# A change to a kernel

A Trainium2 kernel in Tile. Each change is traced through the code before it is run; then its result is given, and at the end why.

## The inputs

From the reference program:

~~~python
kernel_name = 'mk_cond_seq_d4_seqx_r2_1ec00c'
~~~

The reference program's inputs, by name, type and shape:

~~~text
x: float32 [8, 512, 512]
condB_dt: float32 [8]
itok_B_34_63: int32 [8]
fside_Bx16xSxS_0: float32 [8, 16, 512, 512]
itok_B_0_7: int32 [8]
condB_safetyscore: float32 [8]
mask_Bx1xSxS_bk0: bool [8, 1, 512, 512]
L0_cond_A_grid: float32 [2, 512, 512]
L0_cond_B_grid: float32 [3, 512, 512]
L1_cond_W_ada: float32 [512, 1024]
L1_cond_b_ada: float32 [1024]
L1_cond_Wq: float32 [512, 512]
L1_cond_bq: float32 [512]
L1_cond_Wk: float32 [512, 512]
L1_cond_bk: float32 [512]
L1_cond_Wv: float32 [512, 512]
L1_cond_bv: float32 [512]
L1_cond_Wo: float32 [512, 512]
L1_cond_bo: float32 [512]
L1_cond_W1: float32 [512, 2048]
L1_cond_b1: float32 [2048]
L1_cond_W2: float32 [2048, 512]
L1_cond_b2: float32 [512]
L1_cond_g2: float32 [512]
L1_cond_beta2: float32 [512]
L2_cond_Wi: float32 [8, 512, 2048]
L2_cond_bi: float32 [8, 2048]
L2_cond_Wo: float32 [8, 2048, 512]
L2_cond_bo: float32 [8, 512]
L2_cond_gamma: float32 [8, 512]
L2_cond_beta: float32 [8, 512]
L3_cond_U: float32 [512, 32]
L3_cond_V: float32 [512, 32]
L3_cond_safety_bias: float32 [512]
L3_cond_gate_w1: float32 [128, 512]
L3_cond_gate_b1: float32 [128]
L3_cond_gate_w2: float32 [1, 128]
L3_cond_gate_b2: float32 [1]
L3_cond_resp_w: float32 [512, 32]
L3_cond_resp_b: float32 [512]
~~~

## The kernel

This version passes the check below. Parts that the changes do not touch are left out, as marked.

~~~python
import math
from contextlib import ExitStack
import numpy as np
import concourse.bass as bass
import concourse.tile as tile
from concourse import mybir
from concourse.masks import make_identity
from concourse._compat import with_exitstack
F32 = mybir.dt.float32
BF16 = mybir.dt.bfloat16
I32 = mybir.dt.int32
U8 = mybir.dt.uint8
# ... lines 13 to 15 left out
PSUM = bass.MemoryType.PSUM
NB = 8
S = 512
D = 512
P = 128
R = 4
NH = 16
HD = 32
FF = 2048
NJ = FF // P
KC = D // P
RK = 32
NEG = -1.0e30
QSCALE = 1.0 / math.sqrt(HD)
LN_EPS = 1e-5
LN_EPS2 = 1e-12
GS_EPS = 1e-8
@with_exitstack
def fused_kernel(ctx: ExitStack, tc: tile.TileContext, a: dict):
    nc = tc.nc
    const = ctx.enter_context(tc.tile_pool(name="const", bufs=1))
    small = ctx.enter_context(tc.tile_pool(name="small", bufs=4))
    xp = ctx.enter_context(tc.tile_pool(name="xp", bufs=1))
    ident = const.tile([P, P], F32, name="ident")
    make_identity(nc, ident)
    mhalf = const.tile([P, R], F32, name="mhalf")
    nc.gpsimd.memset(mhalf, -0.5)
    phalf = const.tile([P, 1], F32, name="phalf")
    nc.gpsimd.memset(phalf, 0.5)
    sc1 = const.tile([P, KC, NB], F32, name="sc1")
    shift = const.tile([P, KC, NB], F32, name="shift")
    eidx = const.tile([1, NB], I32, name="eidx")
    nc.sync.dma_start(eidx, a["eidx"][None, :])
    sigs = const.tile([P, NB], F32, name="sigs")
    nc.sync.dma_start(sigs, a["safety"][None, :].to_broadcast([P, NB]))
    nc.scalar.activation(sigs, sigs, AF.Sigmoid)
    xt = [xp.tile([P, R, D], F32, name=f"x{b}", tag=f"x{b}") for b in range(NB)]
    def rstd_of(var, eps, n, tag):
        v = small.tile([P, n], F32, name=f"{tag}_v", tag=f"{tag}_v")
        nc.vector.tensor_scalar(v, var, eps, None, ALU.add)
        r = small.tile([P, n], F32, name=f"{tag}_r", tag=f"{tag}_r")
# ... lines 57 to 71 stand in the diff
        nc.sync.dma_start(wada, a["W_ada"].rearrange("(k p) m -> p k m", p=P))
        ti = ep.tile([P, NB], I32, name="ti")
        nc.scalar.dma_start(ti, a["tok"][None, :].to_broadcast([P, NB]))
        freq = ep.tile([P, 2], F32, name="freq")
        nc.scalar.dma_start(freq, a["c_freq"])
        bada = ep.tile([P, 2 * KC], F32, name="bada")
        nc.scalar.dma_start(bada, a["b_ada"])
        tf = ep.tile([P, NB], F32, name="tf")
        nc.vector.tensor_copy(tf, ti)
        nc.vector.tensor_scalar(tf, tf, 40.0, None, ALU.mult)
        ang = ep.tile([P, 2, NB], F32, name="ang")
        for c in range(2):
            nc.vector.tensor_scalar(ang[:, c, :], tf, freq[:, c : c + 1], None, ALU.mult)
        kk = ep.tile([P, 2, NB], F32, name="kk")
        magic = 12582912.0
        nc.vector.tensor_scalar(kk, ang, 1.0 / (2.0 * math.pi), magic, ALU.mult, ALU.add)
        nc.vector.tensor_scalar(kk, kk, magic, None, ALU.subtract)
# ... lines 89 to 95 left out
        sc = ep.tile([P, KC, NB], F32, name="sc")
        nc.scalar.activation(sc[:, 0:2, :], ang, AF.Sin)
        neg = ep.tile([P, 2, NB], F32, name="neg")
# ... lines 99 to 103 left out
        pe = eps_.tile([P, 2 * KC, NB], F32, name="pe")
        for m in range(2 * KC):
            for k in range(KC):
                nc.tensor.matmul(
                    pe[:, m, :], lhsT=wada[:, k, m * P : (m + 1) * P], rhs=sc[:, k, :],
                    start=(k == 0), stop=(k == KC - 1),
                )
        for m in range(KC):
# ... lines 112 to 121 stand in the diff
        cp = ctx.enter_context(tc.tile_pool(name="coef", bufs=1))
        ihalf = cp.tile([P, P], F32, name="ihalf")
        nc.gpsimd.tensor_scalar_mul(ihalf, ident, 0.5)
        inhalf = cp.tile([P, P], F32, name="inhalf")
        nc.gpsimd.tensor_scalar_mul(inhalf, ident, -0.5)
# ... lines 127 to 133 left out
        nc.scalar.dma_start(gw, a["c_ghost"].to_broadcast([P, 16]))
        dth = cp.tile([P, NB], F32, name="dth")
        nc.scalar.dma_start(dth, a["dt"][None, :].to_broadcast([P, NB]))
        nc.vector.tensor_scalar(dth, dth, 0.5, None, ALU.mult)
        xe = cp.tile([2 * NB, D], F32, name="xe")
        def load_halo(t, src):
            nc.sync.dma_start(t[:, 1 : R + 1, :], src.rearrange("(p r) j -> p r j", r=R))
            nc.gpsimd.dma_start(
                t[1:P, 0, :], src[0 : S - R, :].rearrange("(p r) j -> p r j", r=R)[:, R - 1, :]
            )
            nc.gpsimd.dma_start(
                t[0 : P - 1, R + 1, :], src[R:S, :].rearrange("(p r) j -> p r j", r=R)[:, 0, :]
            )
            nc.scalar.dma_start(t[0:1, 0, :], src[0:1, :])
            nc.scalar.dma_start(t[P - 1 : P, R + 1, :], src[S - 1 : S, :])
        def ghost_q(q, rows, tag):
            n = q.shape[0]
            d = small.tile([n, rows, 2], F32, name=f"{tag}_d", tag=f"{tag}_d")
            nc.vector.tensor_tensor(d, q[:, :, 1:513:511], q[:, :, 2:512:509], ALU.subtract)
# ... lines 153 to 155 left out
        def ghost_ab(ga, gb, rows, tag):
            n = ga.shape[0]
            t = small.tile([n, 2, rows, 8], F32, name=f"{tag}_g", tag=f"{tag}_g")
            for i, (u, v) in enumerate(
                ((ga[:, :, 1:5], gb[:, :, 0:4]), (gb[:, :, 508:512], ga[:, :, 509:513]))
            ):
                for k, w in enumerate((u, v)):
                    o = 8 * i + 4 * k
                    nc.vector.tensor_tensor(
                        t[:, i, :, 4 * k : 4 * k + 4],
                        w,
                        gw[:n, None, o : o + 4].to_broadcast([n, rows, 4]),
# ... lines 168 to 171 left out
        with tc.tile_pool(name="raw", bufs=1) as rp:
# ... lines 173 to 175 left out
            b1 = rp.tile([P, R, D], F32, name="b1")
# ... lines 177 to 187 left out
        with tc.tile_pool(name="edge", bufs=1) as gp:
# ... lines 189 to 208 left out
            pp = gp.tile([n, 3, D], F32, name="pp")
# ... lines 210 to 225 left out
            nc.vector.tensor_tensor(s1, ec[:, 11, :], ec[:, 10, :], ALU.subtract)
# ... lines 227 to 230 left out
            nc.vector.tensor_tensor(acc, acc, ga[:, 0, 1:513], ALU.subtract)
            nc.vector.tensor_tensor(acc, acc, gb[:, 0, 0:512], ALU.subtract)
            nc.vector.scalar_tensor_tensor(xe, acc, dte, fe[:, 0, :], ALU.mult, ALU.add)
            nc.vector.tensor_scalar(xe, xe, 0.0, None, ALU.max)
        wp = ctx.enter_context(tc.tile_pool(name="l0", bufs=1))
        ps = ctx.enter_context(tc.tile_pool(name="l0_ps", bufs=2, space=PSUM))
        for b in range(NB):
            f = wp.tile([P, R + 2, D], F32, name=f"f_{b}", tag="f", bufs=2)
            load_halo(f, a["x"][b])
            fc = f[:, 1 : R + 1, :]
            acc = [ps.tile([P, D], F32, name=f"l0_{b}_{r}", tag=f"l0_{r}") for r in range(R)]
            def add(w, rows, first=False, last=False):
                for r in range(R):
                    nc.tensor.matmul(acc[r], lhsT=w, rhs=rows(r), start=first, stop=last)
            q = wp.tile([P, R + 2, 514], F32, name=f"q_{b}", tag="q")
            nc.vector.tensor_tensor(q[:, :, 1:513], b2, f, ALU.mult)
            ghost_q(q, R + 2, "q")
            t = wp.tile([P, R + 2, D], F32, name=f"t_{b}", tag="t")
            nc.vector.tensor_tensor(t, q[:, :, 2:514], q[:, :, 0:512], ALU.subtract)
            add(inhalf, lambda r: t[:, r, :], first=True)
            add(ihalf, lambda r: t[:, r + 2, :])
            for k, (coef, rows) in enumerate(
                ((ce, f[:, 0:R, :]), (cg, f[:, 2 : R + 2, :]), (cc, fc))
            ):
                e = wp.tile([P, R, D], F32, name=f"e_{b}_{k}", tag="e", bufs=2)
                nc.vector.tensor_tensor(e, coef, rows, ALU.mult)
                add(ident, lambda r: e[:, r, :])
            ga = wp.tile([P, R, 513], F32, name=f"ga_{b}", tag="ga")
            gb = wp.tile([P, R, 513], F32, name=f"gb_{b}", tag="gb")
# ... lines 260 to 262 left out
            add(ident, lambda r: ga[:, r, 0:512])
            add(ident, lambda r: gb[:, r, 1:513], last=True)
            x = xt[b]
            for r in range(R):
                nc.vector.scalar_tensor_tensor(
                    x[:, r, :], acc[r], dth[:, b : b + 1], fc[:, r, :], ALU.mult, ALU.add
                )
# ... lines 270 to 277 stand in the diff
        pp = ctx.enter_context(tc.tile_pool(name="ap", bufs=2))
        ps = ctx.enter_context(tc.tile_pool(name="a_ps", bufs=1, space=PSUM))
        pin = tc.keep_in_program_order
        def mm(out, lhsT, rhs, start, stop):
            pin(nc.tensor.matmul(out, lhsT=lhsT, rhs=rhs, start=start, stop=stop))
        def tp(out, src):
# ... lines 284 to 290 stand in the diff
        nc.scalar.dma_start(bqk[:, 1, :], a["bk"])
        bvc = wp.tile([P, KC], F32, name="bvc")
# ... lines 293 to 299 stand in the diff
            mm(pb, bvr[:, k, :], w["Wo"][:, k, :], k == 0, k == KC - 1)
        nc.vector.tensor_tensor(bo, pb, bo, ALU.add)
        mask, x1s, qs, ks, vs, cts = {}, {}, {}, {}, {}, {}
        def load_mask(b, r):
            mu = pp.tile([P, S], U8, name=f"mu_{b}_{r}", tag="mu", bufs=2)
            nc.sync.dma_start(mu, a["mask"][b, 0].rearrange("(p r) k -> r p k", r=R)[r])
            m = pp.tile([P, S], BF16, name=f"mk_{b}_{r}", tag=f"mk{r}", bufs=1)
            pin(nc.scalar.activation(m, mu, AF.Copy, scale=NEG))
            mask[b, r] = m
        def x1_in(b, c):
# ... lines 310 to 316 stand in the diff
                pin(nc.scalar.activation(tv, tr, AF.Identity, bias=h, scale=g))
            else:
                pin(nc.vector.tensor_scalar(tv, tr, g, h, ALU.mult, ALU.add))
            x1s[b, c] = t
        def x1_back(b, r):
            tr = ps.tile([P, KC, P], F32, name=f"xb_{b}_{r}", tag="tr", bufs=2)
            for c in range(KC):
                tp(tr[:, c, :], x1s[b, c][:, r::R])
            pin(
                nc.vector.tensor_tensor(
                    xt[b][:, r, :], tr.rearrange("p c f -> p (c f)"), bo, ALU.add
# ... lines 328 to 334 left out
        def q_block(b, c):
            pr = ps.tile([P, S], F32, name=f"pq_{b}_{c}", tag="m")
# ... lines 337 to 341 left out
            t = pp.tile([P, S], F32, name=f"qt_{b}_{c}", tag="qt")
            pin(
# ... lines 344 to 349 left out
        def k_block(b, c):
            pr = ps.tile([P, S], F32, name=f"pk_{b}_{c}", tag="m")
# ... lines 352 to 356 left out
            t = pp.tile([P, S], F32, name=f"kt_{b}_{c}", tag="kt")
            pin(nc.scalar.activation(t, pr, AF.Identity, bias=bqk[:, 1, c : c + 1]))
            ks[b, c] = t
        def v_block(b, m):
            pr = ps.tile([P, D], F32, name=f"pv_{b}_{m}", tag="m")
            half = block(
                pr,
                lambda k: x1s[b, k][:, m * P : (m + 1) * P],
                lambda k: w["Wv"][:, k, :],
# ... lines 366 to 372 stand in the diff
            o = ps.tile([P, D], F32, name=f"o_{b}_{r}", tag="m")
            half = block(
                o, lambda k: cts[b, k][:, r * P : (r + 1) * P], lambda k: w["Wo"][:, k, :]
            )
# ... lines 377 to 382 stand in the diff
            if t in (0, 4, 8):
                jobs.append(q_block(b, t // 4 + 1))
            elif t in (1, 5, 9):
                jobs.append(k_block(b, t // 4 + 1))
            elif t in (2, 3, 6, 7):
                if b:
                    jobs.append(o_block(b - 1, (2, 3, 6, 7).index(t)))
            elif n < NB:
                if t == 11:
                    jobs.append(q_block(n, 0))
                elif t == 13:
                    jobs.append(k_block(n, 0))
                else:
                    jobs.append(v_block(n, (10, 12, 14, 15).index(t)))
            if n < NB:
                if t == 9:
                    jobs.append(x1_in(n, c) for c in range(KC))
                if t in (11, 12, 13, 14):
# ... lines 401 to 406 stand in the diff
        pts, ctxs = {}, {}
        def load_bias(b, c, r):
            for u in range(2):
                hp = 2 * c + u
                bt = pp.tile([P, 2, S], F32, name=f"bt_{b}_{r}_{hp}", tag="bt", bufs=8)
                nc.sync.dma_start(
                    bt,
                    a["bias"][b, 2 * hp : 2 * hp + 2].rearrange("h (p r) k -> r p h k", r=R)[r],
                )
                bias[b, c, r, u] = bt
        def add_mask(b, c, r):
            for u in range(2):
                bt = bias[b, c, r, u]
                pin(
                    nc.gpsimd.tensor_tensor(
                        bt, bt, mask[b, r][:, None, :].to_broadcast([P, 2, S]), ALU.add
                    )
                )
        def scores(b, c, r):
            for i in range(4):
                s = ps.tile([P, S], F32, name=f"s_{b}_{c}_{r}_{i}", tag=f"s{i}")
# ... lines 428 to 433 left out
            sums[b, c, r] = pp.tile([P, 4], F32, name=f"sums_{b}_{c}_{r}", tag="sums", bufs=8)
        def softmax(b, c, r, u):
            bt = bias[b, c, r, u]
            for i in range(2):
                h = 2 * u + i
                mn = small.tile([P, 1], F32, name=f"mn_{b}_{c}_{r}_{h}", tag=f"mn{h}")
                pin(
# ... lines 441 to 444 left out
                pin(
                    nc.scalar.activation(
                        bt[:, i, :], bt[:, i, :], AF.Exp, bias=mn, scale=-1.0,
                        accum_out=sums[b, c, r][:, h : h + 1],
                    )
                )
        def turned(b, c, r, u):
            bt = bias.pop((b, c, r, u))
            for i in range(2):
# ... lines 454 to 459 left out
                tr = ps.tile([P, KC, P], F32, name=f"tr_{b}_{c}_{r}_{h}", tag="tr", bufs=2)
# ... lines 461 to 468 left out
                ctxs[b, c] = ps.tile([P, R, P], F32, name=f"ctx_{b}_{c}", tag="ctx")
# ... lines 470 to 479 left out
        def inverse(b, c, r):
            rs = small.tile([P, 4], F32, name=f"rs_{b}_{c}_{r}", tag="rs")
            pin(nc.vector.reciprocal(rs, sums.pop((b, c, r))))
            rw = pp.tile([P, 4, HD], F32, name=f"rw_{b}_{c}_{r}", tag="rw", bufs=4)
            pin(nc.scalar.copy(rw, rs[:, :, None].to_broadcast([P, 4, HD])))
            sums["w", b, c, r] = rw
        def divide(b, c):
            rb = ps.tile([P, R, P], F32, name=f"rb_{b}_{c}", tag="tr", bufs=2)
            for r in range(R):
                tp(rb[:, r, :], sums.pop(("w", b, c, r)).rearrange("p h d -> p (h d)"))
            rbs = pp.tile([P, S], F32, name=f"rbs_{b}_{c}", tag="rbs", bufs=1)
            pin(nc.scalar.copy(rbs, rb.rearrange("f r p -> f (r p)")))
            ct = pp.tile([P, S], F32, name=f"ct_{b}_{c}", tag="ct", bufs=5)
            pin(
                nc.vector.tensor_tensor(
                    ct, ctxs.pop((b, c)).rearrange("f r p -> f (r p)"), rbs, ALU.mult
# ... lines 496 to 498 left out
        def drain(jobs):
            for _ in jobs:
                pass
        units = [(b, c, r) for b in range(NB) for c in range(KC) for r in range(R)]
# ... lines 503 to 517 left out
        for i in range(n + 2):
            now = units[i] if i < n else None
            old = units[i - 1] if 1 <= i <= n else None
            two = units[i - 2] if i >= 2 else None
            jobs = fill(now[0], 4 * now[1] + now[2]) if now else iter(())
# ... lines 523 to 525 left out
            for u in range(2):
                if old:
                    turned(*old, u)
                if now:
                    softmax(*now, u)
                next(jobs, None)
            drain(jobs)
            if pair and two[2] == R - 1:
                divide(two[0], two[1])
            if old:
# ... lines 536 to 596 stand in the diff
            nc.vector.tensor_scalar(d, d, GS_EPS, None, ALU.add)
            r = small.tile([n, 1], F32, name="gs_r", tag="gs_r")
# ... lines 599 to 627 stand in the diff
                nc.tensor.transpose(tr[:, c, :], qm[:, c * P : (c + 1) * P], ident[:n, :n])
            qd = ap.tile([P, KC, n], F32, name="qd", tag="qd", bufs=1)
            nc.vector.tensor_copy(qd, tr)
            pg = ps.tile([RK, RK], F32, name="pg", tag="tr")
            for c in range(KC):
                nc.tensor.matmul(
                    pg, lhsT=qd[:, c, RK:n], rhs=qd[:, c, RK:n], start=(c == 0), stop=(c == KC - 1)
                )
            g = ap.tile([RK, RK], F32, name="gram", tag="gram", bufs=1)
            nc.vector.tensor_copy(g, pg)
            ph = ps.tile([RK, RK], F32, name="ph", tag="tr")
            nc.tensor.matmul(ph, lhsT=g, rhs=qm[0:RK, 0:RK], start=True, stop=True)
            h = ap.tile([RK, RK], F32, name="hmat", tag="hmat", bufs=1)
            nc.vector.tensor_copy(h, ph)
            pw = ps.tile([P, KC, RK], F32, name="pw", tag="tr")
            for c in range(KC):
                nc.tensor.matmul(
# ... lines 645 to 696 stand in the diff
        nc.scalar.dma_start(gb1, a["gb1"])
        gw2c = wp.tile([P, 1], F32, name="gw2c")
        nc.scalar.dma_start(gw2c, a["gw2T"])
        gw2 = wp.tile([P, P], F32, name="gw2")
# ... lines 701 to 776 stand in the diff
            nc.vector.tensor_scalar(h1, h1, 0.0, None, ALU.max)
            pz = ps.tile([P, 1], F32, name=f"pz_{b}", tag="tr")
            nc.tensor.matmul(pz, lhsT=gw2, rhs=h1, start=True, stop=True)
# ... lines 780 to 821 stand in the diff
    sel = np.zeros((2 * RK, RK, 2 * RK), np.float32)
    below = np.zeros((2 * RK, RK), np.float32)
    for i in range(RK):
        sel[i, i, :RK] = 1.0
        sel[RK + i, i, RK:] = 1.0
        below[i + 1 : RK, i] = -1.0
        below[RK + i + 1 :, i] = -1.0
    wa, wb = [3.5, -4.5, 2.5, -0.5], [0.5, -1.5, 1.5, -0.5]
    return {
        "c_freq": f.astype(np.float32).reshape(2, P).T,
        "c_sel": sel,
        "c_below": below,
        "c_ghost": np.array([wa + wb + wa[::-1] + wb[::-1]], np.float32),
        "c_sign": np.array([[1.0]] * NB + [[-1.0]] * NB, np.float32),
    }
def lay_out(i):
# ... lines 838 to 841 left out
    for A_, B_ in ((A, B), (A[:, ::-1], B[:, ::-1])):
        sides.append(np.concatenate([A_[0, :3], B_[0, :4], B_[2, :3], A_[1, :1], B_[1, :1]]))
    arrays = {
# ... lines 845 to 847 left out
        "bias": i["fside_Bx16xSxS_0"],
        "eidx": i["itok_B_0_7"],
# ... lines 850 to 853 left out
        "edge_f": np.concatenate([x[:, :4], x[:, : S - 5 : -1]]),
# ... lines 855 to 859 left out
        "b1": columns(i["L1_cond_b1"]),
        "g2": columns(i["L1_cond_g2"]),
        "beta2": columns(i["L1_cond_beta2"]),
        "Wi": i["L2_cond_Wi"],
        "bi": i["L2_cond_bi"].reshape(8, NJ, P).transpose(0, 2, 1),
        "Wo_e": i["L2_cond_Wo"],
        "bo_e": i["L2_cond_bo"],
        "gamma": i["L2_cond_gamma"],
# ... lines 868 to 896 left out
~~~

## The check

Each version is built for the chip and then run in the instruction-level simulator with its race detector on. The run must end, and the outputs must be finite and agree with the reference within bounds. A version can fail by a data race, a semaphore race, a deadlock, NaN or inf, wrong values, a read of memory that it has not written, or a refusal by the build. The simulator fills memory that was never written with NaN and refuses most reads of bytes that still belong to an earlier tile. Tile gives a tile its slot at its first write; tiles of one tag take their slots in the order in which the code first writes them, while other ready work may be reordered; a deadlock over slots is found when the kernel is built.

## Change 1, to the kernel above

~~~diff
--- before.py
+++ after.py
@@ -57,15 +57,16 @@
         nc.gpsimd.tensor_tensor(r, v, mhalf[:, :n], ALU.pow)
         return r
     def layernorm(dst, src, eps, tag):
-        st = small.tile([P, R, 6], F32, name=f"{tag}_st", tag=f"{tag}_st")
-        mv = small.tile([P, R, 2], F32, name=f"{tag}_mv", tag=f"{tag}_mv")
-        for r in range(R):
-            nc.vector.bn_stats(st[:, r, :], src[:, r, :])
+        n = len(src)
+        st = small.tile([P, n, 6], F32, name=f"{tag}_st", tag=f"{tag}_st")
+        mv = small.tile([P, n, 2], F32, name=f"{tag}_mv", tag=f"{tag}_mv")
+        for r in range(n):
+            nc.vector.bn_stats(st[:, r, :], src[r])
             nc.vector.bn_aggr(mv[:, r, :], st[:, r, :])
-        rs = rstd_of(mv[:, :, 1], eps, R, tag)
-        for r in range(R):
+        rs = rstd_of(mv[:, :, 1], eps, n, tag)
+        for r in range(n):
             nc.vector.tensor_scalar(
-                dst[:, r, :], src[:, r, :], mv[:, r, 0:1], rs[:, r : r + 1], ALU.subtract, ALU.mult
+                dst[r], src[r], mv[:, r, 0:1], rs[:, r : r + 1], ALU.subtract, ALU.mult
             )
     with tc.tile_pool(name="emb", bufs=1) as ep, tc.tile_pool(name="emb_ps", bufs=1, space=PSUM) as eps_:
         wada = ep.tile([P, KC, 2 * D], F32, name="wada")
@@ -112,10 +113,19 @@
             nc.vector.tensor_scalar(sc1[:, m, :], pe[:, m, :], bada[:, m : m + 1], 1.0, ALU.add, ALU.add)
             nc.vector.tensor_scalar(shift[:, m, :], pe[:, KC + m, :], bada[:, KC + m : KC + m + 1], None, ALU.add)
     grid_stage(tc, a, const, small, xt, layernorm, ident)
-    attention_stage(tc, a, small, xt, ident, sc1, shift)
+    io = ctx.enter_context(tc.tile_pool(name="io", bufs=1))
+    g2 = const.tile([P, 2, KC], F32, name="g2")
+    nc.scalar.dma_start(g2[:, 0, :], a["g2"])
+    nc.scalar.dma_start(g2[:, 1, :], a["beta2"])
     wl3 = const.tile([P, KC, RK], F32, name="wl3")
-    ffn_stage(tc, a, small, xt, ident, layernorm, phalf, wl3)
-    expert_stage(tc, a, const, small, xt, ident, eidx, sigs, layernorm, wl3)
+    first = attention_stage(tc, a, small, xt, ident, sc1, shift, io, g2, mhalf)
+    mlp_stage(tc, a, small, io, xt, ident, eidx, sigs, layernorm, phalf, wl3, g2, first)
+def w8(pool, name):
+    return pool.tile([P, KC, D], F32, name=name, tag="w8", bufs=4)
+def load_w1(nc, t, a, g):
+    nc.sync.dma_start(t, a["W1"].rearrange("(k p) f -> p k f", p=P)[:, :, g * D : (g + 1) * D])
+def load_w2(nc, t, a, g):
+    nc.sync.dma_start(t, a["W2"][g * D : (g + 1) * D, :].rearrange("(j p) d -> p j d", p=P))
 def grid_stage(tc, a, const, small, xt, layernorm, ident):
     nc = tc.nc
     with ExitStack() as ctx:
@@ -270,8 +280,9 @@
             nc.scalar.activation(x, x, AF.Relu)
             nc.sync.dma_start(x[0:1, 0, :], xe[b : b + 1, :])
             nc.sync.dma_start(x[P - 1 : P, R - 1, :], xe[NB + b : NB + b + 1, :])
-            layernorm(x, x, LN_EPS, "ln0")
-def attention_stage(tc, a, small, xt, ident, sc1, shift):
+            rows = [x[:, r, :] for r in range(R)]
+            layernorm(rows, rows, LN_EPS, "ln0")
+def attention_stage(tc, a, small, xt, ident, sc1, shift, io, g2, mhalf):
     nc = tc.nc
     with ExitStack() as ctx:
         wp = ctx.enter_context(tc.tile_pool(name="aw", bufs=1))
@@ -284,7 +295,7 @@
             pin(nc.tensor.transpose(out, src, ident))
         w = {}
         for n in ("Wq", "Wk", "Wv", "Wo"):
-            w[n] = wp.tile([P, KC, D], F32, name=n)
+            w[n] = w8(io, n)
             nc.sync.dma_start(w[n], a[n].rearrange("(k p) m -> p k m", p=P))
         bqk = wp.tile([P, 2, KC], F32, name="bqk")
         nc.scalar.dma_start(bqk[:, 0, :], a["bq"])
@@ -293,7 +304,7 @@
         nc.scalar.dma_start(bvc, a["bv"].rearrange("(k p) -> p k", p=P))
         bo = wp.tile([P, D], F32, name="bo")
         nc.scalar.dma_start(bo, a["bo"][None, :].to_broadcast([P, D]))
-        bvr = pp.tile([P, KC, P], F32, name="bvr", tag="v0", bufs=2)
+        bvr = io.tile([P, KC, P], F32, name="bvr", tag="v0", bufs=2)
         nc.vector.tensor_copy(bvr, bvc[:, :, None].to_broadcast([P, KC, P]))
         pb = ps.tile([P, D], F32, name="pb", tag="m")
         for k in range(KC):
@@ -310,7 +321,7 @@
             tr = ps.tile([P, R, P], F32, name=f"xtr_{b}_{c}", tag="tr", bufs=2)
             for r in range(R):
                 tp(tr[:, r, :], xt[b][:, r, c * P : (c + 1) * P])
-            t = pp.tile([P, S], F32, name=f"x1_{b}_{c}", tag="x1", bufs=4)
+            t = io.tile([P, S], F32, name=f"x1_{b}_{c}", tag="x1", bufs=4)
             tv = t.rearrange("f (p r) -> f r p", r=R)
             g, h = sc1[:, c, b : b + 1], shift[:, c, b : b + 1]
             if c % 2 == 0:
@@ -366,7 +377,7 @@
             )
             yield half(0)
             yield half(1)
-            t = pp.tile([P, D], F32, name=f"v_{b}_{m}", tag=f"v{m}")
+            t = io.tile([P, D], F32, name=f"v_{b}_{m}", tag=f"v{m}", bufs=2)
             pin(nc.scalar.copy(t, pr))
             vs[b, m] = t
         def o_block(b, r):
@@ -377,6 +388,42 @@
             yield half(0)
             yield half(1)
             pin(nc.vector.tensor_tensor(xt[b][:, r, :], o, xt[b][:, r, :], ALU.add))
+        head, h0, hT0 = {}, {}, {}
+        def head_weights():
+            for n in ("w1_0", "w2_0", "w1_1"):
+                head[n] = w8(io, n)
+                (load_w1 if n[1] == "1" else load_w2)(nc, head[n], a, int(n[3]))
+        def head_stats():
+            st = small.tile([P, R, 6], F32, name="h0_st", tag="h0_st", bufs=1)
+            mv = small.tile([P, R, 2], F32, name="h0_mv", tag="h0_mv", bufs=1)
+            for r in range(R):
+                pin(nc.vector.bn_stats(st[:, r, :], xt[0][:, r, :]))
+                pin(nc.vector.bn_aggr(mv[:, r, :], st[:, r, :]))
+            v = small.tile([P, R], F32, name="h0_v", tag="h0_v", bufs=1)
+            pin(nc.vector.tensor_scalar(v, mv[:, :, 1], LN_EPS, None, ALU.add))
+            rs = small.tile([P, R], F32, name="h0_r", tag="h0_r", bufs=1)
+            pin(nc.gpsimd.tensor_tensor(rs, v, mhalf, ALU.pow))
+            head["mv"], head["rs"] = mv, rs
+        def head_norm(r):
+            mv, rs = head["mv"], head["rs"]
+            h0[r] = io.tile([P, D], F32, name=f"h0_{r}", tag="x1", bufs=4)
+            pin(
+                nc.vector.tensor_scalar(
+                    h0[r], xt[0][:, r, :], mv[:, r, 0:1], rs[:, r : r + 1],
+                    ALU.subtract, ALU.mult,
+                )
+            )
+        def head_turn(c):
+            hT0[c] = io.tile([P, S], F32, name=f"hT0_{c}", tag=f"v{c}", bufs=2)
+            tr = ps.tile([P, R, P], F32, name=f"h0tr_{c}", tag="tr", bufs=2)
+            for r in range(R):
+                tp(tr[:, r, :], h0[r][:, c * P : (c + 1) * P])
+            pin(
+                nc.vector.tensor_scalar(
+                    hT0[c], tr.rearrange("f r p -> f (r p)"), g2[:, 0, c : c + 1],
+                    g2[:, 1, c : c + 1], ALU.mult, ALU.add,
+                )
+            )
         def fill(b, t):
             n = b + 1
             jobs = []
@@ -401,6 +448,12 @@
                     jobs.append(x1_back(n, t - 11) for _ in range(1))
                 if t >= 12:
                     jobs.append(load_mask(n, t - 12) for _ in range(1))
+            elif t == 8:
+                jobs.append(head_stats() for _ in range(1))
+            elif t == 10:
+                jobs.append(head_norm(r) for r in range(R))
+            elif t >= 12:
+                jobs.append(head_turn(t - 12) for _ in range(1))
             for j in jobs:
                 yield from j
         bias, ss, sums = {}, {}, {}
@@ -536,61 +589,74 @@
                 inverse(*old)
             if i + 3 < n:
                 load_bias(*units[i + 3])
+            if now == (NB - 1, 0, 2):
+                head_weights()
             if i + 2 < n:
                 add_mask(*units[i + 2])
             if i + 1 < n:
                 scores(*units[i + 1])
         for r in range(R):
             drain(o_block(NB - 1, r))
-def ffn_units(nc, ps, ap, hT, w1, b1, func, w2, hooks, tag):
-    y = [ps.tile([P, D], F32, name=f"y_{tag}_{r}", tag=f"y{r}", bufs=1) for r in range(R)]
+        head["w2_1"] = w8(io, "w2_1")
+        load_w2(nc, head["w2_1"], a, 1)
+        return head, hT0
+def mlp_units(nc, ps, ap, hT, w1, b1, func, w2, hooks, tag, rows=range(R)):
+    lo, n = rows[0] * P, len(rows) * P
+    y = {r: ps.tile([P, D], F32, name=f"y_{tag}_{r}", tag=f"y{r}", bufs=1) for r in rows}
     acts = {}
     def second(j):
-        for r in range(R):
+        for r in rows:
             nc.tensor.matmul(
-                y[r], lhsT=acts[j][:, r * P : (r + 1) * P], rhs=w2(j),
+                y[r], lhsT=acts[j][:, r * P - lo : (r + 1) * P - lo], rhs=w2(j),
                 start=(j == 0), stop=(j == NJ - 1),
             )
     for j in range(NJ):
         for emit in hooks.get(j, []):
             emit()
-        u = ps.tile([P, S], F32, name=f"u_{tag}_{j}", tag="u")
+        u = ps.tile([P, n], F32, name=f"u_{tag}_{j}", tag="u")
         for k in range(KC):
-            nc.tensor.matmul(u, lhsT=w1(j, k), rhs=hT[:, k, :], start=(k == 0), stop=(k == KC - 1))
-        acts[j] = ap.tile([P, S], F32, name=f"act_{tag}_{j}", tag="act", bufs=3)
+            nc.tensor.matmul(
+                u, lhsT=w1(j, k), rhs=hT[k][:, lo : lo + n], start=(k == 0), stop=(k == KC - 1)
+            )
+        acts[j] = ap.tile([P, n], F32, name=f"act_{tag}_{j}", tag="act", bufs=3)
         nc.scalar.activation(acts[j], u, func, bias=b1[:, j : j + 1])
         if j:
             second(j - 1)
     second(NJ - 1)
     return y
-def ffn_stage(tc, a, small, xt, ident, layernorm, phalf, wl3):
+def mlp_stage(tc, a, small, io, xt, ident, eidx, sigs, layernorm, phalf, wl3, g2, first):
     nc = tc.nc
     with ExitStack() as ctx:
         wp = ctx.enter_context(tc.tile_pool(name="fw", bufs=1))
         ap = ctx.enter_context(tc.tile_pool(name="fa", bufs=2))
         ps = ctx.enter_context(tc.tile_pool(name="f_ps", bufs=2, space=PSUM))
-        w1, w2 = [], []
+        def home(g, name):
+            if g < 2:
+                return w8(io, name)
+            return wp.tile([P, KC, D], F32, name=name, tag="w", bufs=4)
+        head, hT0 = first
+        w1, w2 = [head["w1_0"], head["w1_1"]], [head["w2_0"], head["w2_1"]]
+        for g in (2, 3):
+            w1.append(home(g, f"w1_{g}"))
+            load_w1(nc, w1[g], a, g)
+            w2.append(home(g, f"w2_{g}"))
+            load_w2(nc, w2[g], a, g)
         b1 = wp.tile([P, NJ], F32, name="b1")
         nc.scalar.dma_start(b1, a["b1"])
-        g2 = wp.tile([P, 2, KC], F32, name="g2")
-        nc.scalar.dma_start(g2[:, 0, :], a["g2"])
-        nc.scalar.dma_start(g2[:, 1, :], a["beta2"])
         b2 = wp.tile([P, D], F32, name="b2row")
         nc.scalar.dma_start(b2, a["b2"][None, :].to_broadcast([P, D]))
-        for g in range(4):
-            w1.append(wp.tile([P, KC, D], F32, name=f"w1_{g}"))
-            nc.sync.dma_start(w1[g], a["W1"].rearrange("(k p) f -> p k f", p=P)[:, :, g * D : (g + 1) * D])
-            w2.append(wp.tile([P, KC, D], F32, name=f"w2_{g}"))
-            nc.sync.dma_start(w2[g], a["W2"][g * D : (g + 1) * D, :].rearrange("(j p) d -> p j d", p=P))
         n = 2 * RK
         qm = wp.tile([n, D], F32, name="qm")
-        nc.sync.dma_start(qm[0:RK, :], a["UT"])
-        nc.sync.dma_start(qm[RK:n, :], a["VT"])
-        sel = wp.tile([n, RK, n], F32, name="sel")
-        nc.sync.dma_start(sel, a["c_sel"])
+        nc.scalar.dma_start(qm[0:RK, :], a["UT"])
+        nc.scalar.dma_start(qm[RK:n, :], a["VT"])
         below = wp.tile([n, RK], F32, name="below")
-        nc.sync.dma_start(below, a["c_below"])
-        gs = {}
+        nc.scalar.dma_start(below, a["c_below"])
+        qbs = {}
+        def square(src, other, tag):
+            junk = ap.tile([n, D], F32, name=f"junk_{tag}", tag="junk", bufs=1)
+            s = small.tile([n, 1], F32, name=f"{tag}_s", tag=f"{tag}_s")
+            nc.vector.tensor_tensor_reduce(junk, src, other, 1.0, 0.0, ALU.mult, ALU.add, s)
+            return s
         def inverse_norm(n2):
             d = small.tile([n, 1], F32, name="gs_d", tag="gs_d")
             nc.gpsimd.tensor_tensor(d, n2, phalf[:n], ALU.pow)
@@ -599,29 +665,23 @@
             nc.vector.reciprocal(r, d)
             return r
         def gs_a(i):
-            pq = ps.tile([n, D], F32, name=f"pq_{i}", tag="tr")
-            nc.tensor.matmul(pq, lhsT=sel[:, i, :], rhs=qm, start=True, stop=True)
             qb = ap.tile([n, D], F32, name=f"qb_{i}", tag="qb", bufs=1)
-            nc.scalar.copy(qb, pq)
-            junk = ap.tile([n, D], F32, name=f"junk_{i}", tag="junk", bufs=1)
-            n2 = small.tile([n, 1], F32, name=f"n2_{i}", tag="gs_n2")
-            nc.scalar.activation(junk, qb, AF.Square, accum_out=n2)
-            junk2 = ap.tile([n, D], F32, name=f"junk2_{i}", tag="junk2", bufs=1)
-            dot = small.tile([n, 1], F32, name=f"dot_{i}", tag="gs_dot")
-            nc.vector.tensor_tensor_reduce(junk2, qm, qb, 1.0, 0.0, ALU.mult, ALU.add, dot)
-            gs[i] = qb, n2, dot
+            for o in (0, RK):
+                nc.gpsimd.dma_start(
+                    qb[o : o + RK, :], qm[o + i : o + i + 1, None, :].to_broadcast([1, RK, D])
+                )
+            qbs[i] = qb
         def gs_b(i):
-            qb, n2, dot = gs.pop(i)
+            qb = qbs.pop(i)
+            n2 = square(qb, qb, "gn")
+            dot = square(qm, qb, "gd")
             r = inverse_norm(n2)
             al = small.tile([n, 1], F32, name=f"al_{i}", tag="gs_al")
             nc.vector.tensor_scalar(al, dot, r, r, ALU.mult, ALU.mult)
             nc.vector.tensor_tensor(al, al, below[:, i : i + 1], ALU.mult)
             nc.vector.scalar_tensor_tensor(qm, qb, al, qm, ALU.mult, ALU.add)
         def low_rank():
-            junk = ap.tile([n, D], F32, name="junk_f", tag="junk", bufs=1)
-            n2 = small.tile([n, 1], F32, name="n2_f", tag="gs_n2")
-            nc.scalar.activation(junk, qm, AF.Square, accum_out=n2)
-            r = inverse_norm(n2)
+            r = inverse_norm(square(qm, qm, "gn"))
             nc.vector.tensor_scalar(qm, qm, r, None, ALU.mult)
             tr = ps.tile([P, KC, n], F32, name="qtr", tag="tr")
             for c in range(KC):
@@ -645,52 +705,29 @@
                     pw[:, c, :], lhsT=qm[0:RK, c * P : (c + 1) * P], rhs=h, start=True, stop=True
                 )
             nc.vector.tensor_copy(wl3, pw)
-        hTs = {}
-        def norm(b):
-            h = ap.tile([P, R, D], F32, name=f"h_{b}", tag="h")
-            layernorm(h, xt[b], LN_EPS, "ln1")
-            hTs[b] = h
+        hs, hTs = {}, {0: hT0}
+        def add_b2(b):
             nc.gpsimd.tensor_tensor(
                 xt[b], xt[b], b2[:, None, :].to_broadcast([P, R, D]), ALU.add
             )
+        def norm(b):
+            h = [io.tile([P, D], F32, name=f"h_{b}_{r}", tag="x1", bufs=4) for r in range(R)]
+            layernorm(h, [xt[b][:, r, :] for r in range(R)], LN_EPS, "ln1")
+            hs[b] = h
+            add_b2(b)
         def turn(b):
-            h = hTs[b]
-            hT = ap.tile([P, KC, S], F32, name=f"hT_{b}", tag="hT")
+            h, hT = hs.pop(b), []
             for c in range(KC):
+                t = io.tile([P, S], F32, name=f"hT_{b}_{c}", tag=f"v{c}", bufs=2)
                 tr = ps.tile([P, R, P], F32, name=f"htr_{b}_{c}", tag="tr")
                 for r in range(R):
-                    nc.tensor.transpose(tr[:, r, :], h[:, r, c * P : (c + 1) * P], ident)
+                    nc.tensor.transpose(tr[:, r, :], h[r][:, c * P : (c + 1) * P], ident)
                 nc.vector.tensor_scalar(
-                    hT[:, c, :], tr.rearrange("f r p -> f (r p)"), g2[:, 0, c : c + 1],
+                    t, tr.rearrange("f r p -> f (r p)"), g2[:, 0, c : c + 1],
                     g2[:, 1, c : c + 1], ALU.mult, ALU.add,
                 )
+                hT.append(t)
             hTs[b] = hT
-        norm(0)
-        turn(0)
-        for b in range(NB):
-            hooks = {}
-            for s in range(4):
-                i = 4 * b + s
-                hooks.setdefault(4 * s + 1, []).append(lambda i=i: gs_a(i))
-                hooks.setdefault(4 * s + 3, []).append(lambda i=i: gs_b(i))
-            if b + 1 < NB:
-                hooks.setdefault(4, []).append(lambda: norm(b + 1))
-                hooks.setdefault(10, []).append(lambda: turn(b + 1))
-            y = ffn_units(
-                nc, ps, ap, hTs.pop(b),
-                lambda j, k: w1[j // 4][:, k, (j % 4) * P : (j % 4 + 1) * P], b1,
-                AF.Gelu_apprx_sigmoid, lambda j: w2[j // 4][:, j % 4, :], hooks, f"f{b}",
-            )
-            for r in range(R):
-                nc.vector.tensor_tensor(xt[b][:, r, :], y[r], xt[b][:, r, :], ALU.add)
-        low_rank()
-def expert_stage(tc, a, const, small, xt, ident, eidx, sigs, layernorm, wl3):
-    nc = tc.nc
-    with ExitStack() as ctx:
-        wp = ctx.enter_context(tc.tile_pool(name="ew", bufs=1))
-        ep = ctx.enter_context(tc.tile_pool(name="eww", bufs=4))
-        ap = ctx.enter_context(tc.tile_pool(name="ea", bufs=2))
-        ps = ctx.enter_context(tc.tile_pool(name="e_ps", bufs=2, space=PSUM))
         gw1 = wp.tile([P, KC, P], F32, name="gw1")
         nc.scalar.dma_start(gw1, a["gw1T"].rearrange("(k p) m -> p k m", p=P))
         gb1 = wp.tile([P, 1], F32, name="gb1")
@@ -701,76 +738,104 @@
         nc.vector.tensor_copy(gw2, gw2c.to_broadcast([P, P]))
         gb2 = wp.tile([P, 1], F32, name="gb2")
         nc.scalar.dma_start(gb2, a["gb2"][None, :].to_broadcast([P, 1]))
-        rw = wp.tile([RK + 1, D], F32, name="rw")
-        nc.scalar.dma_start(rw[0:RK, :], a["respT"])
-        nc.scalar.dma_start(rw[RK : RK + 1, :], a["resp_b"][None, :])
-        sb = wp.tile([RK + 1, D], F32, name="sb")
-        nc.scalar.dma_start(sb[RK : RK + 1, :], a["safety_bias"][None, :])
-        nc.vector.tensor_tensor(rw[RK : RK + 1, :], rw[RK : RK + 1, :], sb[RK : RK + 1, :], ALU.add)
+        rw = wp.tile([P, D], F32, name="rw")
+        for r in range(R):
+            nc.scalar.dma_start(rw[r * RK : (r + 1) * RK, :], a["respT"])
+        rb = wp.tile([P, D], F32, name="rb")
+        nc.scalar.dma_start(rb, a["resp_b"][None, :].to_broadcast([P, D]))
+        sb = ap.tile([P, D], F32, name="sb", tag="bo_e")
+        nc.scalar.dma_start(sb, a["safety_bias"][None, :].to_broadcast([P, D]))
+        nc.vector.tensor_tensor(rb, rb, sb, ALU.add)
+        ones = wp.tile([1, P], F32, name="ones")
+        nc.gpsimd.memset(ones, 1.0)
         weights = {}
         def load(b):
             e = nc.sync.value_load(eidx[0:1, b : b + 1], min_val=0, max_val=7)
             one = bass.ds(e, 1)
             bi = ap.tile([P, NJ], F32, name=f"bi_{b}", tag="bi")
             nc.sync.dma_start(bi, a["bi"][one].rearrange("o p j -> p (o j)"))
-            wi, wo = [], []
-            for g in range(4):
-                wi.append(ep.tile([P, KC, D], F32, name=f"wi_{b}_{g}", tag="wi"))
-                nc.sync.dma_start(
-                    wi[g],
-                    a["Wi"][one, :, g * D : (g + 1) * D].rearrange("o (k p) f -> p (o k) f", p=P),
-                )
-                wo.append(ep.tile([P, KC, D], F32, name=f"wo_{b}_{g}", tag="wo"))
-                nc.sync.dma_start(
-                    wo[g],
-                    a["Wo_e"][one, g * D : (g + 1) * D, :].rearrange("o (j p) d -> p (o j) d", p=P),
-                )
             rows = []
             for n in ("bo_e", "gamma", "beta"):
                 t = ap.tile([P, D], F32, name=f"{n}_{b}", tag=n)
                 nc.sync.dma_start(t, a[n][one, :].to_broadcast([P, D]))
                 rows.append(t)
-            weights[b] = bi, wi, wo, rows
+            cols = ap.tile([P, 2, KC], F32, name=f"cols_{b}", tag="cols")
+            for i, n in enumerate(("gamma", "beta")):
+                nc.sync.dma_start(cols[:, i, :], a[n][one, :].rearrange("o (k p) -> p (o k)", p=P))
+            wi, wo = [], []
+            for g in range(4):
+                wi.append(home(g, f"wi_{b}_{g}"))
+                nc.sync.dma_start(
+                    wi[g],
+                    a["Wi"][one, :, g * D : (g + 1) * D].rearrange("o (k p) f -> p (o k) f", p=P),
+                )
+                wo.append(home(g, f"wo_{b}_{g}"))
+                nc.sync.dma_start(
+                    wo[g],
+                    a["Wo_e"][one, g * D : (g + 1) * D, :].rearrange("o (j p) d -> p (o j) d", p=P),
+                )
+            weights[b] = bi, wi, wo, rows, cols
         xT = {}
-        def turn(b):
-            t = ap.tile([P, KC, S], F32, name=f"xT_{b}", tag="xT")
+        def expert_turn(b):
+            xT[b] = []
             for c in range(KC):
+                t = io.tile([P, S], F32, name=f"xT_{b}_{c}", tag=f"v{c}", bufs=2)
                 tr = ps.tile([P, R, P], F32, name=f"etr_{b}_{c}", tag="tr")
                 for r in range(R):
                     nc.tensor.transpose(tr[:, r, :], xt[b][:, r, c * P : (c + 1) * P], ident)
-                nc.vector.tensor_copy(t[:, c, :], tr.rearrange("f r p -> f (r p)"))
-            xT[b] = t
+                nc.vector.tensor_copy(t, tr.rearrange("f r p -> f (r p)"))
+                xT[b].append(t)
             bo = weights[b][3][0]
             nc.gpsimd.tensor_tensor(xt[b], xt[b], bo[:, None, :].to_broadcast([P, R, D]), ALU.add)
-        feats = {}
-        def tail_norm(b):
-            x = xt[b]
-            gamma, beta = weights[b][3][1:]
-            layernorm(x, x, LN_EPS2, "ln2")
-            nc.vector.tensor_tensor(x, x, gamma[:, None, :].to_broadcast([P, R, D]), ALU.mult)
-            nc.gpsimd.tensor_tensor(x, x, beta[:, None, :].to_broadcast([P, R, D]), ALU.add)
-        def tail_feats(b):
-            pooled = small.tile([P, KC], F32, name=f"pool_{b}", tag="pool")
+        outs = {}
+        def tail_norm(b, rows):
+            if b not in outs:
+                outs[b] = dict(
+                    o=ap.tile([P, R, D], F32, name=f"o_{b}", tag="o", bufs=1),
+                    ft=ap.tile([P, P], F32, name=f"ft_{b}", tag="ft"),
+                    pooled=[],
+                )
+            o, gamma = outs[b]["o"], weights[b][3][1]
+            xs = [xt[b][:, r, :] for r in rows]
+            layernorm(xs, xs, LN_EPS2, "ln2")
+            m = slice(rows[0], rows[-1] + 1)
+            nc.vector.tensor_tensor(
+                o[:, m, :], xt[b][:, m, :], gamma[:, None, :].to_broadcast([P, len(rows), D]),
+                ALU.mult,
+            )
+        def tail_turn(b, rows):
+            cols = weights[b][4]
+            pooled = small.tile([P, KC], F32, name=f"pool_{b}_{rows[0]}", tag="pool")
+            outs[b]["pooled"].append(pooled)
+            n = len(rows)
             ys = []
             for c in range(KC):
-                tr = ps.tile([P, R, P], F32, name=f"ytr_{b}_{c}", tag="tr")
-                for r in range(R):
-                    nc.tensor.transpose(tr[:, r, :], xt[b][:, r, c * P : (c + 1) * P], ident)
-                ys.append(ap.tile([P, S], F32, name=f"yT_{b}_{c}", tag="yT", bufs=4))
+                tr = ps.tile([P, n, P], F32, name=f"ytr_{b}_{rows[0]}_{c}", tag="tr")
+                for i, r in enumerate(rows):
+                    nc.tensor.transpose(tr[:, i, :], xt[b][:, r, c * P : (c + 1) * P], ident)
+                ys.append(io.tile([P, n, P], F32, name=f"yT_{b}_{rows[0]}_{c}", tag="x1", bufs=4))
                 nc.scalar.activation(
-                    ys[c], tr.rearrange("f r p -> f (r p)"), AF.Copy,
+                    ys[c], tr, AF.Identity, bias=cols[:, 1, c : c + 1], scale=cols[:, 0, c : c + 1],
                     accum_out=pooled[:, c : c + 1],
                 )
-            pf = ps.tile([RK, S], F32, name=f"pf_{b}", tag="tr")
+            pf = ps.tile([P, P], F32, name=f"pf_{b}_{rows[0]}", tag="tr")
             for c in range(KC):
-                nc.tensor.matmul(pf, lhsT=wl3[:, c, :], rhs=ys[c], start=(c == 0), stop=(c == KC - 1))
-            ft = ap.tile([RK + 1, S], F32, name=f"ft_{b}", tag="ft")
-            nc.gpsimd.memset(ft[RK : RK + 1, :], 1.0)
-            nc.vector.tensor_copy(ft[0:RK, :], pf)
+                for i, r in enumerate(rows):
+                    nc.tensor.matmul(
+                        pf[r * RK : (r + 1) * RK, :], lhsT=wl3[:, c, :], rhs=ys[c][:, i, :],
+                        start=(c == 0), stop=(c == KC - 1),
+                    )
+            m = slice(rows[0] * RK, (rows[-1] + 1) * RK)
+            nc.vector.tensor_copy(outs[b]["ft"][m, :], pf[m, :])
+        def gate(b):
+            pooled = outs[b]["pooled"]
+            if len(pooled) > 1:
+                nc.vector.tensor_tensor(pooled[0], pooled[0], pooled[1], ALU.add)
             pg = ps.tile([P, 1], F32, name=f"pg_{b}", tag="tr")
             for c in range(KC):
                 nc.tensor.matmul(
-                    pg, lhsT=gw1[:, c, :], rhs=pooled[:, c : c + 1], start=(c == 0), stop=(c == KC - 1)
+                    pg, lhsT=gw1[:, c, :], rhs=pooled[0][:, c : c + 1],
+                    start=(c == 0), stop=(c == KC - 1),
                 )
             h1 = small.tile([P, 1], F32, name=f"h1_{b}", tag="h1")
             nc.vector.tensor_scalar(h1, pg, 1.0 / S, gb1, ALU.mult, ALU.add)
@@ -780,42 +845,90 @@
             st = small.tile([P, 1], F32, name=f"st_{b}", tag="st")
             nc.scalar.activation(st, pz, AF.Sigmoid, bias=gb2)
             nc.vector.tensor_tensor(st, st, sigs[:, b : b + 1], ALU.mult)
-            feats[b] = ft, st
+            outs[b]["st"] = st
+        def add_beta(b):
+            o, st, beta = outs[b]["o"], outs[b]["st"], weights[b][3][2]
+            nc.vector.scalar_tensor_tensor(beta, rb, st, beta, ALU.mult, ALU.add)
+            nc.gpsimd.tensor_tensor(o, o, beta[:, None, :].to_broadcast([P, R, D]), ALU.add)
         def tail_out(b):
-            ft, st = feats.pop(b)
-            o = ap.tile([P, R, D], F32, name=f"o_{b}", tag="o", bufs=1)
+            t = outs.pop(b)
+            o, ft, st = t["o"], t["ft"], t["st"]
+            last = b == NB - 1
             for r in range(R):
-                po = ps.tile([P, D], F32, name=f"po_{b}_{r}", tag="tr")
-                nc.tensor.matmul(
-                    po, lhsT=ft[:, r * P : (r + 1) * P], rhs=rw, start=True, stop=True
-                )
-                nc.vector.scalar_tensor_tensor(
-                    o[:, r, :], po, st, xt[b][:, r, :], ALU.mult, ALU.add
-                )
-            nc.gpsimd.dma_start(a["out"][b].rearrange("(p r) f -> p r f", r=R), o)
-        load(0)
-        turn(0)
+                po = ps.tile([P, D], F32, name=f"po_{b}_{r}", tag="u" if last and r % 2 else "tr")
+                m = slice(r * RK, (r + 1) * RK)
+                nc.tensor.matmul(po, lhsT=ft[m, :], rhs=rw[m, :], start=True, stop=not last)
+                if last:
+                    nc.tensor.matmul(po, lhsT=ones, rhs=rb[0:1, :], start=False, stop=True)
+                nc.vector.scalar_tensor_tensor(o[:, r, :], po, st, o[:, r, :], ALU.mult, ALU.add)
+                if last and r % 2:
+                    nc.sync.dma_start(
+                        a["out"][b].rearrange("(p r) f -> p r f", r=R)[:, r - 1 : r + 1, :],
+                        o[:, r - 1 : r + 1, :],
+                    )
+            if not last:
+                nc.gpsimd.dma_start(a["out"][b].rearrange("(p r) f -> p r f", r=R), o)
+        def at(hooks, j, f, *args):
+            hooks.setdefault(j, []).append(lambda: f(*args))
+        add_b2(0)
         for b in range(NB):
             hooks = {}
+            if b == NB - 1:
+                at(hooks, 1, load, 0)
+                at(hooks, 10, expert_turn, 0)
+            for s in range(4):
+                at(hooks, 4 * s, gs_a, 4 * b + s)
+                at(hooks, 4 * s + 2, gs_b, 4 * b + s)
             if b + 1 < NB:
-                hooks.setdefault(10, []).append(lambda: turn(b + 1))
-            if b:
-                hooks.setdefault(2, []).append(lambda: tail_norm(b - 1))
-                hooks.setdefault(7, []).append(lambda: tail_feats(b - 1))
-                hooks.setdefault(12, []).append(lambda: tail_out(b - 1))
-            bi, wi, wo, rows = weights[b]
-            if b + 1 < NB:
-                hooks.setdefault(1, []).insert(0, lambda: load(b + 1))
-            y = ffn_units(
-                nc, ps, ap, xT.pop(b),
-                lambda j, k: wi[j // 4][:, k, (j % 4) * P : (j % 4 + 1) * P], bi,
-                AF.Gelu, lambda j: wo[j // 4][:, j % 4, :], hooks, f"e{b}",
+                at(hooks, 4, norm, b + 1)
+                at(hooks, 10, turn, b + 1)
+            y = mlp_units(
+                nc, ps, ap, hTs.pop(b),
+                lambda j, k: w1[j // 4][:, k, (j % 4) * P : (j % 4 + 1) * P], b1,
+                AF.Gelu_apprx_sigmoid, lambda j: w2[j // 4][:, j % 4, :], hooks, f"f{b}",
             )
             for r in range(R):
                 nc.vector.tensor_tensor(xt[b][:, r, :], y[r], xt[b][:, r, :], ALU.add)
-        tail_norm(NB - 1)
-        tail_feats(NB - 1)
-        tail_out(NB - 1)
+        every = range(R)
+        for b in range(NB):
+            hooks = {}
+            last = b == NB - 1
+            if b == 0:
+                at(hooks, 2, low_rank)
+            else:
+                at(hooks, 2, tail_norm, b - 1, every)
+                at(hooks, 6, tail_turn, b - 1, every)
+                at(hooks, 8, gate, b - 1)
+                at(hooks, 9, add_beta, b - 1)
+                at(hooks, 12, tail_out, b - 1)
+            if not last:
+                at(hooks, 1, load, b + 1)
+                at(hooks, 10, expert_turn, b + 1)
+            bi, wi, wo = weights[b][:3]
+            for rows in (range(0, 2), range(2, 4)) if last else (every,):
+                if rows[0]:
+                    hooks = {}
+                    at(hooks, 2, tail_norm, b, range(0, 2))
+                    at(hooks, 6, tail_turn, b, range(0, 2))
+                y = mlp_units(
+                    nc, ps, ap, xT[b],
+                    lambda j, k: wi[j // 4][:, k, (j % 4) * P : (j % 4 + 1) * P], bi,
+                    AF.Gelu, lambda j: wo[j // 4][:, j % 4, :], hooks, f"e{b}_{rows[0]}", rows,
+                )
+                for r in rows:
+                    nc.vector.tensor_tensor(xt[b][:, r, :], y[r], xt[b][:, r, :], ALU.add)
+        b = NB - 1
+        o, beta = outs[b]["o"], weights[b][3][2]
+        nc.gpsimd.tensor_tensor(
+            o[:, 0:2, :], o[:, 0:2, :], beta[:, None, :].to_broadcast([P, 2, D]), ALU.add
+        )
+        tail_norm(b, range(2, 4))
+        tail_turn(b, range(2, 4))
+        nc.vector.tensor_tensor(
+            o[:, 2:4, :], o[:, 2:4, :], beta[:, None, :].to_broadcast([P, 2, D]), ALU.add
+        )
+        gate(b)
+        tail_out(b)
 def shape_constants():
     half = D // 2
     f = np.exp(np.arange(half, dtype=np.float32) * np.float32(-math.log(10000.0) / (half - 1)))
~~~

### Trace

1. Hunks in order.
 - `layernorm` takes lists of row APs.
 - The caller adds pool `io`, `g2`, an earlier `wl3`, and helpers `w8`, `load_w1`, `load_w2`.
 - Attention: Wq..Wo move to tag `w8` (bufs=4); `bvr`, `x1` and `v{m}` move to `io`. `head_*` jobs run at t=8, 10 and 12..15 of b=7. `head_weights` runs at unit (7,0,2), and `w2_1` is loaded at the end.
 - `mlp_units` gains `rows`; the FFN and expert stages merge.
 - Gram-Schmidt broadcasts by a gpsimd DMA instead of a matmul with `sel`.
 - The expert tail uses 32-partition feature blocks (`ft`, `rw`, `pf`), `cols`, `add_beta`, and a split last batch with a `ones` matmul.

2. `layernorm`: `n = len(src)` is 4 or 2, and `mhalf[:, :n]` covers both. The in-place `rows, rows` call takes all statistics before its first write. Closed.

3. Do the `w8` loads at unit (7,0,2) wait in a circle? The four slots hold Wq, Wk, Wv, Wo. Wv's last reader is `v_block(7,3)`, at b=6, t=15. Wq's is `q_block(7,3)` at t=8, and Wk's is `k_block(7,3)` at t=9. So `w1_0` finds Wv's slot free, while `w2_0` and `w1_1` wait for Wq and Wk. Bias loads traced later on sync have tag `bt`; they are ready work that may pass an unready load, so t=8 is reached. `w2_1` follows `o_block(7,3)`, the last reader of Wo. No cycle.

4. Head jobs: is batch 0 final? `o_block(0, r)` is issued during b=1, so `xt[0]` is finished at b=7. `head_norm` at t=10 needs four `x1` slots; `x1_7_c` is last read by q and k blocks at t=8 and t=9, and `drain(jobs)` ends each unit. `hT0_c` takes a `v{c}` slot: with bufs=2 the holders are v_6 and v_7, and v_6 is done once the lagging units of b=6 pass. The `elif t == 8` chain belongs to `if n < NB`, so it runs only for b=7. `add_b2(0)` follows these reads in trace order. Closed.

5. Space in `mlp_stage`, bytes per partition: xt 65536; io 32768+8192+16384=57344; fw 32768+11552=44320; fa 33216 (act 6144, junk and qb 4096, three row tags 12288, o 8192, ft 1024, rest 1472). The sum is 200416. Printed `const` tiles add 1440, and the visible `small` tags about 5.8 KB, giving about 207.7 KB. The Trainium skill's SBUF page leaves about 208 KiB, 212992. It fits with some 5 KB over, apart from tags on omitted lines. PSUM: y0..y3 take 4 banks, `u` 2 and `tr` 2, exactly 8.

6. Gram-Schmidt: `qb[o : o + RK, :]` receives `qm[o + i]` repeated 32 times, the same selection `sel` made. `gs_a(i)` is traced at j=4s, after `gs_b(i-1)` at the previous j=4s-2, so row i is current. The source has one partition in dim 0 and a zero-step repeat, not a partition step. Source shape `[1, RK, D]` faces destination `[RK, D]`: element counts agree; whether the builder demands equal ranks is not printed. `gs_b(31)` falls at j=14 of f7, and `low_rank` at j=2 of e0. Closed except for that rank.

7. Expert weights and rows: `load(0)` at f7 j=1 needs `w1_0` free after j=3; matmuls up to then do not need the new load. `beta_{b+1}` waits for `beta_{b-1}`, last used in `add_beta(b-1)` at j=9. That instruction needs `st`, `o` and old rows, nothing from `load(b+1)`, so no cycle. `bo_e` holds sb, bo_e_0, then bo_e_1 over the finished sb. `xT_0` at f7 j=10 takes hT_6's slots. Closed.

8. Split batch 7: pass two has lo=256, n=256; `hT[k][:, 256:512]` feeds u, and r=3 reads acts columns 128..255. `xt[7]` rows 0,1 are final before `tail_norm(7, range(0, 2))`; `o_7` waits for `o_6`'s output DMA. `pooled` receives two tiles, summed in `gate`. Algebra for b<7: x·gamma + (beta + st·rb) + st·(ft·rw), as before. For b=7 the `rb` term enters inside `po` and is multiplied by st. Values agree.

9. `pf` in `tail_turn`: outputs at partitions 0, 32, 64, 96 open four groups in one bank. By the skill's PSUM page, `first_mm` clears bank × quadrant only, so groups in different quadrants are independent. K=128 on each, so these are column tiles, which may share a bank. Closed.

10. `tail_out`: `lhsT=ft[m, :], rhs=rw[m, :]` has K=32 at partitions 32r, so its row tile is r. Can two row tiles meet in one bank? For b<7 each `po` gets one matmul with start and stop, and reuse of the slot follows the Vector read. Closed for those batches.

11. For b=7 a second write follows at once: `nc.tensor.matmul(po, lhsT=ones, rhs=rb[0:1, :], start=False, stop=True)`. `ones` and `rb[0:1]` start at partition 0, so this is row tile 0. At r=0 both are tile 0. At r=1 the first uses partitions 32..63 and the second partition 0; r=2 and r=3 pair 64 and 96 with 0. Both write all 128 partitions and 512 columns of the same `po` bank. Does anything separate them? Both are TensorE, with no wait on another engine between; the Vector read comes after both. Tile gives two TensorE instructions queue order only, which does not suffice across row tiles of one tiling mode. The skill's PSUM page says different row tiles may not access one bank at once, and reports a collision for such writes into one bank × quadrant at four or more fp32 columns. Accumulation order in the queue does not close this, since row tiles run concurrently.

12. Remaining places: `cols` loads use the one-element form of `bvc`. Each `rw` quarter has its own load; `rb` and `ones` are written before use. The final gpsimd and Vector adds touch disjoint row pairs of `o`.

13. Weighing: the one access nothing printed closes is the pair in step 11, met at r=1 of the last batch under every schedule that keeps the pair adjacent. The rank mismatch in step 6 is weaker and would show earlier, at the build. The forecast is a PSUM bank conflict in `tail_out(7)`; what stays uncertain is whether the detector treats row tiles of one queue as concurrent.

Verdict before the run: it fails with a data race (chance of passing: 42 in 100).

### Result

The version failed with a data race.

~~~text
PsumBankConflict: PSUM bank conflict (core 0): PE WRITE(po_7_1_16496) and the earlier PE WRITE(po_7_1_16496) both use PSUM bank 4, partitions 0-31, and nothing orders them: the earlier instruction is PE instruction #7425 and engine PE is only synchronized with PE instructions through #7420. PSUM collision: two Tensor Engine matmuls from different row tiles (stationary operands at SBUF partitions 32 and 0, tiling mode 32x128) write the same PSUM bank quadrant (partitions 0-127 and 0-127) without ordering. The PE array runs different row tiles of one tiling mode concurrently; on trn2 this is NRT error 1004 (PSUM_COLLISION) at 4 or more fp32 columns per matmul and silently wrong sums at 1-2 columns.
Prior Instruction I-16497 :  PE Matmult wait:S[DVE_49]>=1990 out=[dt.float32@po_7_1_16496_set:[[512, 128], [1, 512]]] in=[dt.float32@rw_11159_set+16384:[[512, 32], [1, 512]], dt.float32@ft_7_16257_set+4096:[[128, 32], [1, 128]]] start_tensor_calc=True stop_tensor_calc=False tile_size=(32, 128) tile_position=(32, 0) 
Current Instruction I-16498 :  PE Matmult out=[dt.float32@po_7_1_16496_set:[[512, 128], [1, 512]]] in=[dt.float32@rb_11164_set:[[512, 1], [1, 512]], dt.float32@ones_11169_set:[[128, 1], [1, 128]]] start_tensor_calc=False stop_tensor_calc=True tile_size=(32, 128) tile_position=(0, 0) 
~~~

## Trying a fix

Step 11 found it: `po_7_1` takes its K=32 product at position (32, 0) and its K=1 product at (0, 0), unordered. A repair can put both on one row tile. `rb` repeats its row on all 128 partitions, so a full-height `ones` lets the second start at 32r too.

~~~diff
--- before.py
+++ after.py
@@ -747,5 +747,5 @@
         nc.scalar.dma_start(sb, a["safety_bias"][None, :].to_broadcast([P, D]))
         nc.vector.tensor_tensor(rb, rb, sb, ALU.add)
-        ones = wp.tile([1, P], F32, name="ones")
+        ones = wp.tile([P, P], F32, name="ones")
         nc.gpsimd.memset(ones, 1.0)
         weights = {}
@@ -860,5 +860,6 @@
                 nc.tensor.matmul(po, lhsT=ft[m, :], rhs=rw[m, :], start=True, stop=not last)
                 if last:
-                    nc.tensor.matmul(po, lhsT=ones, rhs=rb[0:1, :], start=False, stop=True)
+                    k = slice(r * RK, r * RK + 1)
+                    nc.tensor.matmul(po, lhsT=ones[k, :], rhs=rb[k, :], start=False, stop=True)
                 nc.vector.scalar_tensor_tensor(o[:, r, :], po, st, o[:, r, :], ALU.mult, ALU.add)
                 if last and r % 2:
~~~

For each r both writes into `po` now start at partition 32r, so they share a row tile and queue order suffices. The four `po` tiles lie in separate slots. `ones` keeps its 512 bytes per partition, and the values do not change. The remaining risk is a wrong value in the last batch, since the first run stopped before any comparison; the algebra of step 8 makes that unlikely. Chance of passing: 88 in 100.

The patched version passed the check.

The patched version passed the check, so the race is gone and the last batch's values agree; it was not run on a chip. This cures the fault: both products of each `po` of the last batch now use one row tile, where queue order is enough. It adds no wait and gives up no part of the change. The printed code shows no other tile summed from two row tiles.

## Why change 1 failed

The deciding rule is that different row tiles of one tiling mode may not write the same quadrant of one PSUM bank at once, and that queue order does not keep them apart; it comes from the page that step 11 cites and from the message. A chip would meet the fault too: the page measures error 1004 at four or more fp32 columns, and `po` has 512.

Before change 1 each `po` got one matmul, the bias being row `RK` of `rw`, so no second write existed.

The trace in hindsight. Step 11 decided it, and the result settles the open doubt of step 13: the detector does treat row tiles of one queue as concurrent.

The rank doubt in step 6, `[1, RK, D]` against `[RK, D]`, is settled too, since the version built and ran to batch 7; the patched version keeps those lines and passed. That the kernel fits, which step 5 left open for tags on omitted lines, is borne out by the build. The agreement of values in step 8 is borne out by the patched version.

To carry over. When two matmuls, accumulating or not, write the same quadrant of one PSUM bank with no wait between them, compare the start partitions of their stationary operands: if they fall in different row tiles of one tiling mode, TensorE queue order does not keep the two writes apart.
